# A change to a kernel

A Trainium2 kernel in raw Bass. Each change is traced through the code before it is run; then its result is given, and at the end why.

## The inputs

The reference program's inputs, by name, type and shape:

~~~text
x: float32 [6250, 128]
src: int32 [106250]
dst: int32 [106250]
edge_attr_20: float32 [106250, 20]
edge_weight: float32 [106250]
L0_gnn_phi_w1: float32 [3, 256, 256]
L0_gnn_phi_b1: float32 [3, 256]
L0_gnn_phi_w2: float32 [3, 256, 128]
L0_gnn_phi_b2: float32 [3, 128]
L0_gnn_psi_w1: float32 [3, 128, 256]
L0_gnn_psi_b1: float32 [3, 256]
L0_gnn_psi_w2: float32 [3, 256, 128]
L0_gnn_psi_b2: float32 [3, 128]
L0_gnn_proj_w: float32 [128, 128]
L0_gnn_proj_b: float32 [128]
L1_gnn_W_in2f: float32 [128, 128]
L1_gnn_W_f1: float32 [20, 128]
L1_gnn_b_f1: float32 [128]
L1_gnn_W_f2: float32 [128, 128]
L1_gnn_b_f2: float32 [128]
L1_gnn_W_o1: float32 [128, 128]
L1_gnn_b_o1: float32 [128]
L1_gnn_W_o2: float32 [128, 128]
L1_gnn_b_o2: float32 [128]
~~~

## The kernel

This version passes the check below. Parts that the changes do not touch are left out, as marked.

~~~python
import numpy as np
import concourse.bass as bass
from concourse import mybir
from contextlib import ExitStack
F32 = mybir.dt.float32
BF16 = mybir.dt.bfloat16
I32 = mybir.dt.int32
ALU = mybir.AluOpType
ACT = mybir.ActivationFunctionType
P = 128
NODES, EDGES, D, H, RBF, LAYERS = 6250, 106250, 128, 256, 20, 3
TILES = 4
GROUP = TILES * P
UNROLL = 4
GROUPS = -(-EDGES // (GROUP * UNROLL)) * UNROLL
AHEAD = 4
TABLE = (GROUPS + AHEAD) * TILES
WIN = 42
WIN3 = 3 * WIN
CHUNK = 512
CHUNKS = -(-NODES // CHUNK)
NPAD = CHUNK * CHUNKS
CT = CHUNK // P
NB = -(-NODES // P)
STEP = 8
STEPS = GROUPS * TILES // STEP
CLEARS = STEPS
TAIL = CLEARS - NB
PER_CHUNK = STEPS // CHUNKS
SLOTS = 6
SORTED = -(-(GROUPS + NB) // SLOTS) * SLOTS
assert CLEARS >= NB + SORTED - GROUPS
SPARE = SORTED + NB
ROW = D + 1
LOG2 = float(np.log(2.0))
EPS = 1e-5
EDGE_TILES = GROUPS * TILES
FULL_TILES, REST = NODES // P, NODES % P
def build(nc, xT, xN, src, dst, rcut, fT, phi_w1, phi_b1, phi_w2, phi_b2, psi_w1, psi_b1, psi_w2,
          psi_b2, psi_b2_last, proj_w, proj_b, w_in2f, w_f1, b_f1, w_f2, b_f2, w_o1, b_o1, w_o2, b_o2, out):
    ctx = ExitStack()
    with ctx:
        def sb(name, shape, dt=F32):
            return ctx.enter_context(nc.sbuf_tensor(name, shape, dt))
        def ps(name, shape, dt=F32):
            return ctx.enter_context(nc.psum_tensor(name, shape, dt))
        def sem(name):
            return ctx.enter_context(nc.semaphore(name))
        B_d = [nc.dram_tensor(f"B_table{l}", [NPAD, H], F32, kind="Internal").ap() for l in range(LAYERS)]
        A3_d = [nc.dram_tensor(f"A_table{l}", [NPAD * 3, H], BF16, kind="Internal").ap() for l in range(LAYERS)]
        hf3_d = nc.dram_tensor("filter_table", [NPAD * 3, D], BF16, kind="Internal").ap()
        hf_edge_d = nc.dram_tensor("filter_rows_by_edge", [EDGE_TILES * P, D], F32, kind="Internal").ap()
        sorted_d = nc.dram_tensor("sorted_messages", [(SPARE + NB) * GROUP, ROW], F32, kind="Internal").ap()
# ... lines 54 to 62 left out
        pw = sb("pw", [P, D])
        pb_col = sb("pb_col", [P, 1])
# ... lines 65 to 92 left out
        G = sb("G", [P, UNROLL, TILES * H])
# ... lines 94 to 97 left out
        M = sb("M", [P, 2, TILES * H])
        S = sb("S", [P, 3, P])
        agg = sb("agg", [P, 3, NPAD])
        inv = sb("inv", [P, NPAD])
        hT = sb("hT", [P, NPAD])
# ... lines 103 to 114 left out
        xres = G[:, 2, CHUNK:2 * CHUNK]
        h_b = G[:, 3, 0:CHUNK]
# ... lines 117 to 134 left out
        def part(n, dt=F32):
            at = taken[0]
            taken[0] += n
            assert taken[0] <= 2 * NPAD
            words = zone[:, at:at + n]
            return words if dt == F32 else words.bitcast(dt)
# ... lines 141 to 170 left out
        PX = ps("PX", [P, 4, 512])
        PO = ps("PO", [P, 2, 512])
        PT = ps("PT", [P, 2, 512])
# ... lines 174 to 202 left out
        s_M = sem("messages_ready")
        s_seg = sem("messages_summed")
        s_S = sem("sums_copied")
        s_back = sem("sums_transposed")
        s_acc = sem("agg_added")
        s_zero = sem("agg_zeroed")
        s_z = sem("z_ready")
        s_t = sem("vector_step")
        s_m = sem("mean_ready")
        s_u = sem("u_ready")
        s_ur = sem("u_relu")
        s_v = sem("v_ready")
        s_x0 = sem("x_chunk_copied")
        s_r = sem("psi_relu_ready")
        s_inv = sem("inverse_counts")
        s_h = sem("h_ready")
        s_tp = sem("table_product")
        s_bev = sem("B_rows_copied")
        s_at = sem("A_split_step")
        s_am = sem("A_two_parts")
        s_lo = sem("A_third_part")
        s_store = [sem(f"table_stored{i}") for i in range(2)]
        s_xres = sem("x_rows_in")
        s_y = sem("y_ready")
        s_var = sem("variances_ready")
        s_std = sem("std_ready")
        s_x1 = sem("x1_ready")
        s_x1p = sem("x1_transposed")
        s_x1T = sem("x1T_copied")
        s_keep = sem("features_kept")
        s_nx = sem("x1_normed")
        s_bn = sem("statistics_step")
        s_nt = sem("newton_step")
        s_ot = sem("output_vector_step")
        s_hf = sem("hf_product")
        s_hs = sem("hf_split_step")
# ... lines 239 to 270 left out
        s_o1 = sem("o1_ready")
        s_oa = sem("o_act_step")
        s_osp = sem("o_softplus")
        s_o2 = sem("o2_ready")
        s_oy = sem("residual_added")
# ... lines 276 to 278 left out
        N_W = 24
        block = ctx.enter_context(nc.Block())
        def any_outside(eng):
            eng.wait_ge(s_os, 6)
            return eng.value_load(outside_i[0:1, 0:1], min_val=0, max_val=P * TABLE) > 0
        chunk = lambda k: bass.ds(k * CHUNK, CHUNK)
        @block.sync
        def _(sp):
            sp.dma_start(src_t[:, :], src).then_inc(s_tab, 16)
            sp.dma_start(G[:, 0, 0:TABLE].bitcast(I32), dst).then_inc(s_tab, 16)
            sp.dma_start(hT[:, :], xT).then_inc(s_tab, 16)
            loads = [
                (w1[:, :, 0:H], phi_w1[:, 0:P, :].rearrange("l p f -> p l f")),
# ... lines 292 to 323 left out
            def stored(eng, n):
                for half in range(2):
                    eng.wait_ge(s_store[half], (n + 1) * CHUNKS * 32)
            def load_window(l, g, u):
                c = l * GROUPS + g
                if not (isinstance(c, int) and c < UNROLL):
                    sp.wait_ge(s_X, c - UNROLL + 1)
                b = sp.value_load(base_i[0:1, bass.ds(g, 1)], min_val=0, max_val=NODES)
                table, width = (A3_d[l], H) if l < LAYERS else (hf3_d, D)
                sp.dma_start(A3[:, u, 0:width], table[bass.ds(b * 3, WIN3), :]).then_inc(s_win[u], 16)
            with nc.allow_non_contiguous_dma(reason="rows of a table"):
# ... lines 335 to 353 left out
                def load_x_rows(k):
                    sp.dma_start(xres.rearrange("p (t d) -> p t d", d=D),
                                 xN[chunk(k), :].rearrange("(t p) d -> p t d", p=P)).then_inc(s_xres, 16)
                load_x_rows(0)
                with sp.Fori(1, CHUNKS, 1) as k:
# ... lines 359 to 366 left out
                def load_f(i, u):
                    g = i * UNROLL + u
                    if not (isinstance(g, int) and g < UNROLL):
                        sp.wait_ge(s_Z, g - UNROLL + 1)
                    sp.dma_start(fbuf[:, u, :], fT[:, bass.ds(g * GROUP, GROUP)]).then_inc(s_f[u], 16)
# ... lines 372 to 387 left out
                def load_rows(i, u):
                    g = i * SLOTS + u
                    if not (isinstance(g, int) and g < SLOTS):
                        sp.wait_ge(s_seg1, g - SLOTS + 1)
                    sp.dma_start(sorted_rows[:, u, :, :], sorted_d[bass.ds(g * GROUP, GROUP), :].rearrange(
                        "(t p) w -> p t w", p=P)).then_inc(s_row[u], 16)
# ... lines 394 to 409 left out
        def _(pool):
# ... lines 411 to 436 left out
            def third_part(n, k):
                for half in range(2):
                    q = (n * CHUNKS + k) * 2 + half
                    pool.wait_ge(s_am, q + 1)
                    pool.tensor_tensor(out=A3st[:, half, :, 2, :], in0=Ar, in1=A3st[:, half, :, 1, :],
                                       op=ALU.subtract).then_inc(s_lo, 1)
            def rows_in_out(l, i):
                for u in range(UNROLL):
# ... lines 445 to 452 left out
                    for j in range(TILES):
                        at = bass.IndirectOffsetOnAxis(ap=idx[:, u * TILES + j:u * TILES + j + 1], axis=0)
                        if l < LAYERS:
                            pool.indirect_dma_start(
                                out=G[:, u, j * H:(j + 1) * H], out_offset=None, in_=B_d[l][:, :], in_offset=at,
                                bounds_check=last_row, oob_is_err=False).then_inc(s_G[u], 16)
                        else:
                            pool.indirect_dma_start(
                                out=sorted_d[:, :], out_offset=at, in_=rows[:, u, j, :], in_offset=None,
                                bounds_check=last_row, oob_is_err=False).then_inc(s_G[u], 16)
            with pool.Fori(0, CHUNKS, 1) as k:
                third_part(0, k)
            for l in range(LAYERS):
# ... lines 466 to 470 left out
                with pool.If(any_outside(pool)):
# ... lines 472 to 474 left out
                    with pool.Fori(0, EDGE_TILES, 1) as t:
                        pool.wait_ge(s_far_idx, l * EDGE_TILES + t + 2)
                        pool.reg_add(last_row, row_before, 1)
                        pool.indirect_dma_start(
                            out=far_B, out_offset=None, in_=B_d[l][:, :],
                            in_offset=bass.IndirectOffsetOnAxis(ap=far_i[:, 2:3], axis=0),
                            bounds_check=last_row, oob_is_err=False).then_inc(s_far_rows[l], 16)
                        pool.indirect_dma_start(
                            out=far_A3.rearrange("p c f -> p (c f)"), out_offset=None,
                            in_=A3_d[l].rearrange("(n c) f -> n (c f)", c=3),
                            in_offset=bass.IndirectOffsetOnAxis(ap=far_i[:, 1:2], axis=0),
                            bounds_check=last_row, oob_is_err=False).then_inc(s_far_rows[l], 16)
                if l < LAYERS - 1:
                    with pool.Fori(0, CHUNKS, 1) as k:
                        pool.wait_ge(s_z, l * CHUNKS + k + 1)
                        pool.tensor_copy(agg[:, 0, chunk(k)], zeros[:, 0:1].to_broadcast([P, CHUNK])).then_inc(s_zero, 1)
                        pool.tensor_copy(agg[:, 1, chunk(k)], zeros[:, 0:1].to_broadcast([P, CHUNK])).then_inc(s_zero, 1)
                        third_part(l + 1, k)
            with pool.Fori(0, CHUNKS, 1) as k:
                pool.wait_ge(s_z, (LAYERS - 1) * CHUNKS + k + 1)
                pool.tensor_copy(agg[:, 0, chunk(k)], zeros[:, 0:1].to_broadcast([P, CHUNK])).then_inc(s_zero, 1)
            pool.iota(iota_t, pattern=[[1, SORTED]], base=0, channel_multiplier=0,
                      allow_small_or_imprecise_dtypes=True).then_inc(s_zero, 1)
            pool.memset(zero_rows, 0.0).then_inc(s_zero, 1)
            def mask_prefixes(k, first=False):
                for n in range(PER_CHUNK):
                    at = k * PER_CHUNK + n
                    pool.wait_ge(s_ps, at + 1)
                    if not (first and n < 2):
                        pool.wait_ge(s_pick, at - 1)
                    pool.tensor_tensor(out=picked[:, n % 2, :, :], in0=one_bucket[:, n % 4, :, :],
                                       in1=prefix[:, n % 2, :].unsqueeze(1).to_broadcast([P, STEP, NB]),
                                       op=ALU.mult).then_inc(s_mul, 1)
                pool.wait_ge(s_hs, 3 * k + 3)
                pool.tensor_tensor(out=H3st[:, :, 2, :], in0=xres_t, in1=H3st[:, :, 1, :],
                                   op=ALU.subtract).then_inc(s_hlo, 1)
            mask_prefixes(0, first=True)
            with pool.Fori(1, CHUNKS, 1) as k:
                mask_prefixes(k)
            pool.wait_ge(s_clear, 16 * CLEARS)
            with pool.If(any_outside(pool)):
                pool.wait_ge(s_xres, 32 * CHUNKS)
                with pool.Fori(0, EDGE_TILES, 1) as t:
                    pool.wait_ge(s_far_idx, LAYERS * EDGE_TILES + t + 2)
                    pool.reg_add(last_row, row_before, 1)
                    pool.indirect_dma_start(
                        out=far_hf3.rearrange("p c f -> p (c f)"), out_offset=None,
                        in_=hf3_d.rearrange("(n c) f -> n (c f)", c=3),
                        in_offset=bass.IndirectOffsetOnAxis(ap=far_i[:, 1:2], axis=0),
                        bounds_check=last_row, oob_is_err=False).then_inc(s_far_rows[LAYERS], 16)
            pool.reg_mov(row_before, (SPARE + NB) * GROUP - 2)
            rows_in_out(LAYERS, 0)
# ... lines 527 to 529 left out
        def _(act):
# ... lines 531 to 533 left out
            def copy_B(n, k):
                for half in range(2):
                    q = (n * CHUNKS + k) * 2 + half
                    act.wait_ge(s_at, 3 * q + 1)
                    if not (isinstance(q, int) and q < 2):
                        act.wait_ge(s_store[half], (n * CHUNKS + k) * 32)
                    act.activation(Bst[:, half, :, :], tab_bank[half][:, :, H:2 * H], ACT.Copy).then_inc(s_bev, 1)
            def hotT_copy(c, s):
                act.wait_ge(s_tr, c + 1)
                if not (isinstance(c, int) and c < 2):
                    act.wait_ge(s_X, c - 1)
                act.activation(hotT[:, s, :], PTb[s][0:WIN3, 0:GROUP], ACT.Copy).then_inc(s_hotT, 1)
            def copy_sums(l, c, s):
                n = 3 if l == 0 else 2
                act.wait_ge(s_seg, c + 1)
                if not (isinstance(c, int) and c < 1):
                    act.wait_ge(s_back, c)
                act.activation(S[0:WIN, 0:n, :], PO[0:WIN, s, 0:n * P].rearrange("w (h f) -> w h f", h=n),
                               ACT.Copy).then_inc(s_S, 1)
            def edge_step(l, g, u, behind=True):
                c = l * GROUPS + g
                if behind:
                    copy_sums(l, c - 2, u % 2)
                hotT_copy(c + 1, (u + 1) % 2)
                act.wait_ge(s_add, c + 1)
                act.activation(M[:, u % 2, :], M[:, u % 2, :], ACT.Relu).then_inc(s_M, 1)
            def node_step(l, k, first=False):
                kk = l * CHUNKS + k
                act.wait_ge(s_u, kk + 1)
                act.activation(u_b[:, 0, :], PX[:, 1, :], ACT.Relu, bias=c1_col[:, l, 0:1]).then_inc(s_ur, 1)
                act.activation(u_b[:, 1, :], PX[:, 2, :], ACT.Relu, bias=c1_col[:, l, 1:2]).then_inc(s_ur, 1)
                if l < LAYERS - 1 and not first:
                    if l == 0:
                        keep(k - 1)
                    copy_B(l + 1, k - 1)
            def keep(k):
                act.wait_ge(s_h, k + 1)
                act.activation(hT[:, chunk(k)], h_b, ACT.Copy).then_inc(s_keep, 1)
            act.wait_ge(s_tab, 48)
            act.activation(h_b, hT[:, 0:CHUNK], ACT.Copy).then_inc(s_x0, 1)
            act.wait_ge(s_tp, 2)
            act.activation(h_b, hT[:, CHUNK:2 * CHUNK], ACT.Copy).then_inc(s_x0, 1)
            copy_B(0, 0)
            with act.Fori(1, CHUNKS - 1, 1) as k:
                act.wait_ge(s_tp, 2 * k + 2)
                act.activation(h_b, hT[:, bass.ds((k + 1) * CHUNK, CHUNK)], ACT.Copy).then_inc(s_x0, 1)
                copy_B(0, k)
            copy_B(0, CHUNKS - 1)
            hotT_copy(0, 0)
            for l in range(LAYERS):
# ... lines 584 to 588 left out
                for n in (2, 1):
                    copy_sums(l, (l + 1) * GROUPS - n, n % 2)
                node_step(l, 0, first=True)
                with act.Fori(1, CHUNKS, 1) as k:
                    node_step(l, k)
# ... lines 594 to 601 left out
            act.wait_ge(s_zero, 3 + (2 * LAYERS - 1) * CHUNKS)
            def copies_of_chunk(k, first=False):
                act.wait_ge(s_x1p, k + 1)
                act.activation(m_b, PX[:, 0, :], ACT.Copy).then_inc(s_x1T, 1)
                for n in range(PER_CHUNK):
                    at = k * PER_CHUNK + n
                    act.wait_ge(s_pre, at + 1)
                    if not (first and n < 2):
                        act.wait_ge(s_mul, at - 1)
                    act.activation(prefix[:, n % 2, :], PX[:, 3, 0:NB], ACT.Copy).then_inc(s_ps, 1)
                    to = act.value_load(zero_list[0:1, bass.ds(at, 1)], min_val=0, max_val=SPARE + NB - 1)
                    act.dma_start(sorted_d[bass.ds(to * GROUP, GROUP), :].rearrange("(t p) w -> p t w", p=P),
                                  zero_rows.unsqueeze(1).to_broadcast([P, TILES, ROW])).then_inc(s_clear, 16)
            copies_of_chunk(0, first=True)
            with act.Fori(1, CHUNKS, 1) as k:
                copies_of_chunk(k)
            def softplus_parts(c, s):
                act.wait_ge(s_Z, c + 1)
                act.activation(a_b, PX[:, s, :], ACT.Abs, bias=bf1_col[:, 0:1]).then_inc(s_abs, 1)
                act.wait_ge(s_abs, c + 1)
                act.activation(e_b, a_b, ACT.Exp, scale=-1.0).then_inc(s_exp, 1)
                act.wait_ge(s_exp, c + 1)
                if not (isinstance(c, int) and c < 1):
                    act.wait_ge(s_sp, c)
                act.activation(l_b, e_b, ACT.Ln, bias=1.0).then_inc(s_ln, 1)
            def filter_step(i, u, far=False):
                g = i * UNROLL + u
                hotT_copy(LAYERS * GROUPS + g + 1, (u + 1) % 2)
                act.wait_ge(s_X, LAYERS * GROUPS + g + 1)
                if not (isinstance(g, int) and g < 2):
                    act.wait_ge(s_prod, g - 1)
                if far:
                    if not (isinstance(g, int) and g < 1):
                        act.wait_ge(s_xj, g)
                    act.dma_start(xj_far.rearrange("p (t d) -> p t d", d=D),
                                  hf_edge_d[bass.ds(g * GROUP, GROUP), :].rearrange(
                                      "(t p) d -> p t d", p=P)).then_inc(s_far_xj, 16)
                    act.wait_ge(s_far_xj, (g + 1) * 16)
                    act.activation(xj_b[:, u % 2, :], xj_far, ACT.Copy).then_inc(s_xj, 1)
                else:
                    act.activation(xj_b[:, u % 2, :], PO[:, u % 2, :], ACT.Copy).then_inc(s_xj, 1)
                softplus_parts(g + 1, (u + 1) % 2)
            act.wait_ge(s_place, 1)
            softplus_parts(0, 0)
            with act.If(any_outside(act)):
                act.wait_ge(s_far_out, 16 * EDGE_TILES)
                for u in range(UNROLL):
                    filter_step(0, u, far=True)
                with act.Fori(1, GROUPS // UNROLL, 1) as i:
                    for u in range(UNROLL):
                        filter_step(i, u, far=True)
            with act.Else():
                for u in range(UNROLL):
                    filter_step(0, u)
                with act.Fori(1, GROUPS // UNROLL, 1) as i:
                    for u in range(UNROLL):
                        filter_step(i, u)
            with act.Fori(0, CHUNKS, 1) as k:
                act.wait_ge(s_o1, k + 1)
                act.activation(m_b, PX[:, 0, :], ACT.Abs, bias=bo1_col[:, 0:1]).then_inc(s_oa, 1)
                act.wait_ge(s_oa, 3 * k + 1)
                act.activation(t_b, m_b, ACT.Exp, scale=-1.0).then_inc(s_oa, 1)
                act.wait_ge(s_oa, 3 * k + 2)
                act.activation(xres, t_b, ACT.Ln, bias=1.0).then_inc(s_oa, 1)
            act.wait_ge(s_var, 2)
            act.activation(std[:, :], veps[:, :], ACT.Sqrt).then_inc(s_std, 1)
        @block.tensor
        def _(pe):
            pe.wait_ge(s_w, 16 * (N_W + 1))
            pe.wait_ge(s_pool0, 14)
            pe.wait_ge(s_c, 3)
            last = pe.matmul(PX[:, 0, 0:GROUPS + AHEAD], first_row[:, :], dst_f[:, 0:TABLE:TILES],
                             start=True, stop=True).then_inc(s_bb, 1)
            pe.wait_ge(s_os, 5)
            pe.matmul(PX[:, 1, 0:1], ones[:, :], outside[:, :], start=True, stop=True).then_inc(s_osum, 1)
            def tables(n, k):
                if n == 0:
                    pe.wait_ge(s_x0, k + 1)
                else:
                    pe.wait_ge(s_h, (n - 1) * CHUNKS + k + 1)
                for half in range(2):
                    q = (n * CHUNKS + k) * 2 + half
                    if not (isinstance(q, int) and q < 2):
                        pe.wait_ge(s_bev, q - 1)
                        pe.wait_ge(s_am, q - 1)
                    for t in range(2):
                        mm = pe.matmul(tab_bank[half][:, t, :],
                                       h_b[:, (2 * half + t) * P:(2 * half + t + 1) * P],
                                       w1[:, n, :], start=True, stop=True)
                    mm.then_inc(s_tp, 1)
            def transposes(c, s):
                pe.wait_ge(s_hot, c + 1)
                if not (isinstance(c, int) and c < 2):
                    pe.wait_ge(s_hotT, c - 1)
                for j in range(TILES):
                    mm = pe.transpose(PTb[s][0:WIN3, j * P:(j + 1) * P], hot3[:, s, j, :], ident_b[:, :])
                mm.then_inc(s_tr, 1)
            def sum_messages(l, c, s, u4):
                pe.wait_ge(s_M, c + 1)
                if not (isinstance(c, int) and c < 2):
                    pe.wait_ge(s_acc, c - 1)
                for j in range(TILES):
                    mm = pe.matmul(PO[0:WIN, s, 0:H], hot[:, u4, j, :], M[:, s, j * H:(j + 1) * H],
                                   start=(j == 0), stop=(j == TILES - 1))
                if l == 0:
                    for j in range(TILES):
                        mm = pe.matmul(PO[0:WIN, s, H:H + P], hot[:, u4, j, :].bitcast(BF16)[:, 1::2],
                                       ones_b[:, :], start=(j == 0), stop=(j == TILES - 1))
                mm.then_inc(s_seg, 1)
            def sums_back(l, c, s):
                pe.wait_ge(s_S, c + 1)
                for h in range(3 if l == 0 else 2):
                    mm = pe.matmul(PO[:, s, 3 * P + h * WIN:3 * P + (h + 1) * WIN], S[:, h, :],
                                   ident[:, 0:WIN], start=True, stop=True)
                mm.then_inc(s_back, 1)
            def edge_step(l, i, u, first=False, behind=True):
                c = l * GROUPS + i * UNROLL + u
                pe.wait_ge(s_hotT, c + 1)
# ... lines 720 to 724 left out
                                   hotT[:, u % 2, j * P:(j + 1) * P], A3[:, u, :], start=True, stop=True)
                mm.then_inc(s_X, 1)
                transposes(c + 1, (u + 1) % 2)
                if behind:
                    sums_back(l, c - 2, u % 2)
                if not first:
                    sum_messages(l, c - 1, (u - 1) % 2, (u - 1) % UNROLL)
            def edge_sums(l, k):
                for h in range(2):
                    mm = pe.matmul(PX[:, 0, :], w2[:, l, h, :], agg[:, h, chunk(k)], start=h == 0, stop=h == 1)
                mm.then_inc(s_z, 1)
            def node_step(l, k, first=False, last=False):
                kk = l * CHUNKS + k
                pe.wait_ge(s_m, kk + 1)
                if l == 0 and not first:
                    pe.wait_ge(s_h, k)
                for h in range(2):
                    mm = pe.matmul(PX[:, 1 + h, :], v1[:, l, h * P:(h + 1) * P], m_b, start=True, stop=True)
                mm.then_inc(s_u, 1)
                if not last:
                    edge_sums(l, k + 1)
                if l < LAYERS - 1 and not first:
                    tables(l + 1, k - 1)
                pe.wait_ge(s_ur, 2 * kk + 2)
                if l == 0:
                    pe.matmul(PX[:, 1, :], pw[:, :], hT[:, chunk(k)], start=True, stop=True)
                if l < LAYERS - 1:
                    for h in range(2):
                        mm = pe.matmul(PX[:, 3, :], v2[:, l, h, :], u_b[:, h, :], start=h == 0, stop=h == 1)
                else:
                    if not first:
                        pe.wait_ge(s_y, k)
                    for t in range(CT):
                        for h in range(2):
                            mm = pe.matmul(PX[:, 3, t * D:(t + 1) * D], u_b[:, h, t * P:(t + 1) * P],
                                           v2[:, l, h, :], start=h == 0, stop=h == 1)
                mm.then_inc(s_v, 1)
            pe.wait_ge(s_c, 6)
            pe.wait_ge(s_os, 6)
            tables(0, 0)
            with pe.Fori(1, CHUNKS, 1) as k:
# ... lines 766 to 769 left out
            for l in range(LAYERS):
                for u in range(UNROLL):
                    edge_step(l, 0, u, first=u == 0, behind=u >= 2)
                with pe.Fori(1, GROUPS // UNROLL, 1) as i:
                    for u in range(UNROLL):
# ... lines 775 to 793 left out
                edge_sums(l, 0)
                node_step(l, 0, first=True)
                with pe.Fori(1, CHUNKS - 1, 1) as k:
                    node_step(l, k)
# ... lines 798 to 805 left out
            def hidden(g, s, u4, step):
                pe.wait_ge(s_f[u4], (step + 1) * 16)
                if not (isinstance(g, int) and g < 2):
                    pe.wait_ge(s_abs, g - 1)
                    pe.wait_ge(s_q, g - 1)
                pe.matmul(PX[:, s, :], wf1[:, :], fbuf[:, u4, :], start=True, stop=True).then_inc(s_Z, 1)
# ... lines 812 to 818 left out
            def sort_step(n, s):
                pe.wait_ge(s_ob, n + 1)
                for t in range(STEP):
                    mm = pe.matmul(PX[:, 3, 0:NB], below[:, :], one_bucket[:, s, t, :],
                                   start=False, stop=True, skip_group_check=True)
                mm.then_inc(s_pre, 1)
                pe.wait_ge(s_ps, n + 1)
                for t in range(STEP):
                    mm = pe.matmul(PX[:, 3, 0:NB], not_below[:, :], one_bucket[:, s, t, :],
                                   start=False, stop=True, skip_group_check=True)
                mm.then_inc(s_cum, 1)
# ... lines 830 to 842 left out
            def filter_step(i, u):
                g = i * UNROLL + u
                c = LAYERS * GROUPS + g
                if u == UNROLL - 1:
                    hidden(g + 1, 0, 0, i + 1)
                else:
                    hidden(g + 1, (u + 1) % 2, u + 1, i)
                pe.wait_ge(s_hotT, c + 1)
                pe.wait_ge(s_win[u], (LAYERS * (GROUPS // UNROLL) + i + 1) * 16)
                if not (isinstance(g, int) and g < 2):
                    pe.wait_ge(s_xj, g - 1)
                    pe.wait_ge(s_prod, g - 1)
                for j in range(TILES):
                    mm = pe.matmul(PO[:, u % 2, j * D:(j + 1) * D], hotT[:, u % 2, j * P:(j + 1) * P],
                                   A3[:, u, 0:D], start=True, stop=True)
                mm.then_inc(s_X, 1)
                transposes(c + 1, (u + 1) % 2)
                pe.wait_ge(s_sp, g + 1)
                pe.matmul(PX[:, 2 + u % 2, :].rearrange("p (t d) -> p t d", d=D), ones_b[:, :],
                          bf2_3[:, :].unsqueeze(1).to_broadcast([P, TILES, D]),
                          start=True, stop=True, skip_group_check=True)
                for j in range(TILES):
                    mm = pe.matmul(PX[:, 2 + u % 2, j * D:(j + 1) * D], sp_b[:, u % 2, j * P:(j + 1) * P],
                                   wf2[:, :], start=False, stop=True, skip_group_check=True)
                mm.then_inc(s_Y, 1)
            hidden(0, 0, 0, 0)
# ... lines 869 to 876 left out
            def sum_sorted(i, u):
                g = i * SLOTS + u
                pe.wait_ge(s_hot128, g + 1)
                if not (isinstance(g, int) and g < 3):
                    pe.wait_ge(s_acc1, g - 2)
                for j in range(TILES):
                    mm = pe.matmul(PX[:, u % 3, 0:P], sorted_rows[:, u, j, 0:D], hot128[:, u % 2, j, :],
                                   start=(j == 0), stop=(j == TILES - 1))
                mm.then_inc(s_seg1, 1)
            for u in range(SLOTS):
                sum_sorted(0, u)
            with pe.Fori(1, SORTED // SLOTS, 1) as i:
                for u in range(SLOTS):
                    sum_sorted(i, u)
            pe.wait_ge(s_acc1, SORTED)
            def out_hidden(k):
                pe.matmul(PX[:, 0, :], wo1[:, :], agg[:, 0, chunk(k)], start=True, stop=True).then_inc(s_o1, 1)
            def out_product(k, first=False):
                pe.wait_ge(s_osp, k + 1)
                if not first:
                    pe.wait_ge(s_oy, k)
                for t in range(CT):
                    mm = pe.matmul(PX[:, 3, t * D:(t + 1) * D], sp_b[:, 0, t * P:(t + 1) * P], wo2[:, :],
                                   start=True, stop=True)
                mm.then_inc(s_o2, 1)
            out_hidden(0)
            pe.wait_ge(s_osp, 1)
            out_hidden(1)
            out_product(0, first=True)
            with pe.Fori(1, CHUNKS - 1, 1) as k:
                pe.wait_ge(s_osp, k + 1)
                out_hidden(k + 1)
                out_product(k)
            out_product(CHUNKS - 1)
        @block.vector
        def _(dve):
            dve.wait_ge(s_w, 16 * (N_W + 1))
            dve.wait_ge(s_tab, 48)
            dve.wait_ge(s_pool0, 14)
            dve.tensor_copy(dst_f[:, :], G[:, 0, 0:TABLE].bitcast(I32)).then_inc(s_c, 1)
            dve.tensor_tensor(out=w1[:, :, 0:H], in0=w1[:, :, 0:H], in1=w1[:, :, H:2 * H],
                              op=ALU.subtract).then_inc(s_c, 1)
            bf2_steps = [0]
            def after_bf2(ins):
                bf2_steps[0] += 1
                ins.then_inc(s_bf2, 1)
                dve.wait_ge(s_bf2, bf2_steps[0])
# ... lines 924 to 963 left out
            def far_indices(n, t, by_source=True):
                dve.wait_ge(s_far_dst, 16 * (n + 1))
                if by_source:
                    dve.tensor_copy(far_i[:, 2:3], src_t[:, bass.ds(t, 1)])
                dve.tensor_scalar(far_i[:, 1:2], far_i[:, 0:1], 0, None, ALU.max)
# ... lines 969 to 1012 left out
                def tile(t):
                    far_indices(LAYERS * EDGE_TILES + t, t, by_source=False)
                    dve.tensor_copy(far_f[:, 0:1], far_i[:, 0:1]).then_inc(s_far_idx, 1)
                    dve.wait_ge(s_far_rows[LAYERS], 16 * (t + 1))
                    if not (isinstance(t, int) and t < 1):
                        dve.wait_ge(s_far_out, 16 * t)
                    dve.tensor_tensor(out=far_hf, in0=far_hf3[:, 0, :], in1=far_hf3[:, 1, :],
                                      op=ALU.add).then_inc(s_far_step, 1)
                    dve.wait_ge(s_far_step, 5 * LAYERS * EDGE_TILES + t + 1)
                    dve.tensor_tensor(out=far_hf, in0=far_hf, in1=far_hf3[:, 2, :],
                                      op=ALU.add).then_inc(s_far_hf, 1)
                    dve.wait_ge(s_far_hf, t + 1)
# ... lines 1025 to 1045 left out
            def build_hot(c, g, s, u4, sums=True):
                if not (isinstance(c, int) and c < 2):
                    dve.wait_ge(s_tr, c - 1)
                if sums and not (isinstance(c, int) and c < UNROLL):
                    dve.wait_ge(s_seg, c - UNROLL + 1)
                for j in range(TILES):
                    col = dst_f[:, bass.ds(g * TILES + j, 1)]
                    if sums:
                        dve.tensor_scalar(hot[:, u4, j, :], iota1[:, :], col, None, ALU.is_equal)
                    last = dve.tensor_scalar(hot3[:, s, j, :], iota3[:, :], col, None, ALU.is_equal)
                last.then_inc(s_hot, 1)
            def accumulate(l, c, g, s):
                b = dve.value_load(base_i[0:1, bass.ds(g, 1)], min_val=0, max_val=NODES)
                dve.wait_ge(s_back, c + 1)
                if not (isinstance(c, int) and c < 1):
                    dve.wait_ge(s_acc, c)
                n = 3 if l == 0 else 2
                window = agg[:, 0:n, bass.ds(b, WIN)]
                dve.tensor_tensor(out=window, in0=window,
                                  in1=PO[:, s, 3 * P:3 * P + n * WIN].rearrange("p (h w) -> p h w", w=WIN),
                                  op=ALU.add).then_inc(s_acc, 1)
            def stage(g, u):
                dve.tensor_copy(idx[:, (u - 1) * TILES:(u + 1) * TILES],
                                src_t[:, bass.ds((g - 1 + UNROLL) * TILES, 2 * TILES)]).then_inc(s_idx, 1)
# ... lines 1070 to 1084 left out
            def statistics(k, n):
                for t in range(CT):
                    last = dve.bn_stats(st4[:, t, :], y_b[:, t * D:(t + 1) * D])
                last.then_inc(s_bn, 1)
                dve.wait_ge(s_bn, 2 * n + 1)
                dve.tensor_copy(stats[:, bass.ds(k * CT, CT), :], st4[:, :, :])
                dve.tensor_copy(inv[:, chunk(k)], y_b).then_inc(s_bn, 1)
                dve.wait_ge(s_bn, 2 * n + 2)
            def inverse_std(n):
# ... lines 1094 to 1117 left out
            def normalise(k, tiles):
                for t in range(tiles):
                    row = inv[:, bass.ds((k * CT + t) * D, D)]
                    last = dve.tensor_scalar(row, row, mean[:, bass.ds(k * CT + t, 1)],
                                             rstd[:, bass.ds(k * CT + t, 1)], ALU.subtract, ALU.mult)
                return last
            def means(l, k):
                kk = l * CHUNKS + k
                dve.wait_ge(s_z, kk + 1)
                dve.scalar_tensor_tensor(out=t_b, in0=agg[:, 2, chunk(k)], scalar=b2_col[:, l:l + 1],
                                         in1=PX[:, 0, :], op0=ALU.mult, op1=ALU.add).then_inc(s_t, 1)
                dve.wait_ge(s_t, 1 + kk + 1)
                dve.tensor_tensor(out=m_b, in0=t_b, in1=inv[:, chunk(k)], op=ALU.mult).then_inc(s_m, 1)
            def node_step(l, k, first=False, last=False):
                kk = l * CHUNKS + k
                if not last:
                    if l == 0:
                        dve.wait_ge(s_inv, k + 2)
                    means(l, k + 1)
                if l < LAYERS - 1:
                    if not first:
                        split_A(l + 1, k - 1)
                    if l == 0 and not (isinstance(k, int) and k >= CHUNKS - 2):
                        dve.reciprocal(inv[:, bass.ds((k + 2) * CHUNK, CHUNK)],
                                       inv[:, bass.ds((k + 2) * CHUNK, CHUNK)]).then_inc(s_inv, 1)
                    dve.wait_ge(s_v, kk + 1)
                    dve.tensor_scalar(r_b, PX[:, 3, :], c2_col[:, l:l + 1], 0.0, ALU.add, ALU.max).then_inc(s_r, 1)
                    dve.wait_ge(s_r, kk + 1)
                    if l == 0:
                        if not first:
                            dve.wait_ge(s_keep, k)
                        dve.scalar_tensor_tensor(out=h_b, in0=PX[:, 1, :], scalar=pb_col[:, 0:1],
                                                 in1=r_b, op0=ALU.add, op1=ALU.add).then_inc(s_h, 1)
                    else:
                        dve.wait_ge(s_keep, CHUNKS)
                        dve.tensor_tensor(out=h_b, in0=hT[:, chunk(k)], in1=r_b, op=ALU.add).then_inc(s_h, 1)
                else:
                    dve.wait_ge(s_v, kk + 1)
                    dve.wait_ge(s_xres, 16 * (k + 1))
                    by_node = lambda b: b.rearrange("p (t d) -> p t d", d=D)
                    dve.tensor_tensor(out=by_node(r_b), in0=by_node(PX[:, 3, :]),
                                      in1=c2_bc[:, :].unsqueeze(1).to_broadcast([P, CT, D]),
                                      op=ALU.add).then_inc(s_r, 1)
                    dve.wait_ge(s_r, kk + 1)
                    dve.tensor_tensor(out=y_b, in0=r_b, in1=xres, op=ALU.add).then_inc(s_y, 1)
                    dve.wait_ge(s_y, k + 1)
                    statistics(k, k)
# ... lines 1165 to 1169 left out
            for l in range(LAYERS):
# ... lines 1171 to 1185 left out
                if l == 0:
                    for k in range(2):
                        dve.reciprocal(inv[:, chunk(k)], inv[:, chunk(k)]).then_inc(s_inv, 1)
                    dve.wait_ge(s_inv, 1)
                means(l, 0)
                node_step(l, 0, first=True)
                with dve.Fori(1, CHUNKS - 2, 1) as k:
                    node_step(l, k)
# ... lines 1194 to 1199 left out
            def x1_rows(k):
                normalise(k, CT).then_inc(s_nx, 1)
                dve.wait_ge(s_nx, k + 1)
                dve.tensor_copy(x_b, inv[:, chunk(k)]).then_inc(s_x1, 1)
            def first_part(k):
                dve.wait_ge(s_hf, k + 1)
                dve.wait_ge(s_xres, (CHUNKS + k) * 16)
                dve.tensor_copy(H3st[:, :, 0, :], hf).then_inc(s_hs, 1)
            def remainder(k):
                dve.wait_ge(s_hs, 3 * k + 1)
                dve.tensor_tensor(out=xres_t, in0=hf, in1=H3st[:, :, 0, :], op=ALU.subtract).then_inc(s_hs, 1)
            def second_part(k):
                dve.wait_ge(s_hs, 3 * k + 2)
                dve.tensor_copy(H3st[:, :, 1, :], xres_t).then_inc(s_hs, 1)
            def shifted_softplus(c, s):
                dve.wait_ge(s_abs, c + 1)
                if not (isinstance(c, int) and c < 1):
                    dve.wait_ge(s_sp, c)
                dve.tensor_scalar(q_b, PX[:, s, :], bf1_col[:, 0:1], 0.0, ALU.add, ALU.max).then_inc(s_q, 1)
                dve.wait_ge(s_q, c + 1)
                dve.wait_ge(s_ln, c + 1)
                if not (isinstance(c, int) and c < 2):
                    dve.wait_ge(s_Y, c - 1)
                dve.scalar_tensor_tensor(out=sp_b[:, s, :], in0=q_b, scalar=-LOG2, in1=l_b,
                                         op0=ALU.add, op1=ALU.add).then_inc(s_sp, 1)
            steps = [0]
            def after(ins):
                steps[0] += 1
                ins.then_inc(s_rt, 1)
                dve.wait_ge(s_rt, steps[0])
# ... lines 1230 to 1281 left out
            def build_buckets(n, s):
                if not (isinstance(n, int) and n < 4):
                    dve.wait_ge(s_cum, n - 3)
                    dve.wait_ge(s_mul, n - 3)
                dve.tensor_tensor(
                    out=one_bucket[:, s, :, :],
                    in0=bucket_b[:, bass.ds(n * STEP, STEP)].unsqueeze(2).to_broadcast([P, STEP, NB]),
                    in1=iota_bb.unsqueeze(1).to_broadcast([P, STEP, NB]),
                    op=ALU.is_equal).then_inc(s_ob, 1)
            def pick_places(n, s):
                dve.wait_ge(s_mul, n + 1)
                dve.tensor_reduce(out=place_f[:, bass.ds(n * STEP, STEP)], in_=picked[:, s, :, :],
                                  axis=mybir.AxisListType.X, op=ALU.add).then_inc(s_pick, 1)
            def steps_of_chunk(k, first=False, last=False):
                x1_rows(k)
                for n in range(PER_CHUNK):
                    at = k * PER_CHUNK + n
                    if not (last and n >= PER_CHUNK - 2):
                        build_buckets(at + 2, (n + 2) % 4)
                    if not (first and n == 0):
                        pick_places(at - 1, (n - 1) % 2)
                    if n == 3:
# ... lines 1304 to 1309 left out
            build_buckets(1, 1)
            steps_of_chunk(0, first=True)
            with dve.Fori(1, CHUNKS - 1, 1) as k:
                steps_of_chunk(k)
# ... lines 1314 to 1318 left out
            def filter_step(i, u):
                g = i * UNROLL + u
                c = LAYERS * GROUPS + g
                landed = (LAYERS * (GROUPS // UNROLL) + i) * TILES * 16
                if u % 2 == 0:
                    dve.wait_ge(s_G[u], landed)
                    dve.wait_ge(s_G[u + 1], landed)
                    dve.tensor_copy(idx[:, u * TILES:(u + 2) * TILES],
                                    place_i[:, bass.ds(g * TILES, 2 * TILES)]).then_inc(s_idx, 1)
                build_hot(c + 2, g + 2, u % 2, 0, sums=False)
                shifted_softplus(g + 1, (u + 1) % 2)
                dve.wait_ge(s_xj, g + 1)
                dve.wait_ge(s_Y, g + 1)
                for j in range(TILES):
                    t = bass.ds(g * TILES + j, 1)
                    dve.scalar_tensor_tensor(out=rows[:, u, j, 0:D], in0=xj_b[:, u % 2, j * D:(j + 1) * D],
                                             scalar=rcut_t[:, t], in1=PX[:, 2 + u % 2, j * D:(j + 1) * D],
                                             op0=ALU.mult, op1=ALU.mult)
                dve.tensor_copy(rows[:, u, :, D], loc_f[:, bass.ds(g * TILES, TILES)]).then_inc(s_prod, 1)
# ... lines 1338 to 1346 left out
            def sorted_step(i, u, behind=True):
                g = i * SLOTS + u
                dve.wait_ge(s_row[u], 16 * (i + 1))
                if not (isinstance(g, int) and g < 2):
                    dve.wait_ge(s_seg1, g - 1)
                dve.tensor_tensor(out=hot128[:, u % 2, :, :],
                                  in0=iota_t[:, 0:P].unsqueeze(1).to_broadcast([P, TILES, P]),
                                  in1=sorted_rows[:, u, :, D:ROW].to_broadcast([P, TILES, P]),
                                  op=ALU.is_equal).then_inc(s_hot128, 1)
                if behind:
                    add_sorted(g - 2, (u - 2) % 3)
            def add_sorted(g, s):
                b = dve.value_load(node_base[0:1, bass.ds(g, 1)], min_val=0, max_val=NB * P)
                dve.wait_ge(s_seg1, g + 1)
                if not (isinstance(g, int) and g < 1):
                    dve.wait_ge(s_acc1, g)
                window = agg[:, 0, bass.ds(b, P)]
                dve.tensor_tensor(out=window, in0=window, in1=PX[:, s, 0:P], op=ALU.add).then_inc(s_acc1, 1)
            for u in range(SLOTS):
                sorted_step(0, u, behind=u >= 2)
            with dve.Fori(1, SORTED // SLOTS, 1) as i:
                for u in range(SLOTS):
                    sorted_step(i, u)
            add_sorted(SORTED - 2, 1)
            add_sorted(SORTED - 1, 2)
            def out_softplus(k, first=False):
                dve.wait_ge(s_oa, 3 * k + 1)
                dve.tensor_scalar(r_b, PX[:, 0, :], bo1_col[:, 0:1], 0.0, ALU.add, ALU.max).then_inc(s_ot, 1)
                dve.wait_ge(s_ot, k + 1)
                dve.wait_ge(s_oa, 3 * k + 3)
                if not first:
                    dve.wait_ge(s_o2, k)
                dve.scalar_tensor_tensor(out=sp_b[:, 0, :], in0=r_b, scalar=-LOG2, in1=xres,
                                         op0=ALU.add, op1=ALU.add).then_inc(s_osp, 1)
            def out_rows(k):
                dve.wait_ge(s_o2, k + 1)
                yk = y_b.rearrange("p (t d) -> p t d", d=D)
                dve.tensor_tensor(out=y_b, in0=inv[:, chunk(k)], in1=PX[:, 3, :], op=ALU.add).then_inc(s_oy, 1)
                dve.wait_ge(s_oy, k + 1)
                dve.tensor_tensor(out=yk, in0=yk, in1=bo2_bc[:, :].unsqueeze(1).to_broadcast([P, CT, D]),
                                  op=ALU.add).then_inc(s_y2, 1)
                dve.wait_ge(s_y2, k + 1)
                statistics(k, CHUNKS + k)
            out_softplus(0, first=True)
            with dve.Fori(1, CHUNKS, 1) as k:
                out_softplus(k)
# ... lines 1393 to 1398 left out
def kernel(**inputs):
# ... lines 1400 to 1404 left out
    def edge_table(v, pad):
        whole = _np.full(GROUPS * GROUP, pad, v.dtype)
        whole[:EDGES] = v
        t = whole.reshape(GROUPS * TILES, P).T
        return _np.ascontiguousarray(_np.concatenate([t, t[:, :AHEAD * TILES]], axis=1))
# ... lines 1410 to 1428 left out
    }
    nc = _bacc.Bacc("TRN2", target_bir_lowering=False, num_devices=1)
    arrays, args = {}, {}
    for name, v in laid.items():
        arrays[f"in_{name}"] = v
        args[name] = nc.dram_tensor(f"in_{name}", v.shape, _mybir.dt.from_np(v.dtype), kind="ExternalInput").ap()
    args["out"] = nc.dram_tensor("out_0", (NODES, D), _mybir.dt.float32, kind="ExternalOutput").ap()
# ... lines 1436 to 1439 left out
~~~

## The check

Each version is built for the chip and then run in the instruction-level simulator with its race detector on. The run must end, and the outputs must be finite and agree with the reference within bounds. A version can fail by a data race, a semaphore race, a deadlock, NaN or inf, wrong values, a read of memory that it has not written, or a refusal by the build. The simulator fills memory that was never written with NaN and refuses most reads of bytes that still belong to an earlier tile. The race detector takes semaphore waits and drains, with what follows from them, as order. Queue order serves between TensorE's matmuls and transposes, except in the row-tile case below; on another engine it does not order a compute instruction's write after an earlier compute instruction's read, whatever the distance. It also counts as data races, when nothing orders them, two engines on one PSUM bank and 32-partition quadrant, reads included; two matmuls from different row tiles of one tiling mode into one bank and quadrant; and two Pool instructions in which different Q7 cores both read or both write the same 16 partitions, the cores being counted from each operand's start partition. A wait on an engine's compute instruction covers its earlier compute instructions. Most reads of SBUF or PSUM bytes last written under another tensor's name are refused, padding included.

## Change 1, to the kernel above

~~~diff
--- before.py
+++ after.py
@@ -215,6 +215,8 @@
         s_x0 = sem("x_chunk_copied")
         s_r = sem("psi_relu_ready")
         s_inv = sem("inverse_counts")
+        s_pr = sem("residual_projected")
+        s_prc = sem("projection_copied")
         s_h = sem("h_ready")
         s_tp = sem("table_product")
         s_bev = sem("B_rows_copied")
@@ -562,6 +564,11 @@
                 act.wait_ge(s_u, kk + 1)
                 act.activation(u_b[:, 0, :], PX[:, 1, :], ACT.Relu, bias=c1_col[:, l, 0:1]).then_inc(s_ur, 1)
                 act.activation(u_b[:, 1, :], PX[:, 2, :], ACT.Relu, bias=c1_col[:, l, 1:2]).then_inc(s_ur, 1)
+                if l == 0:
+                    act.wait_ge(s_pr, k + 1)
+                    if not first:
+                        act.wait_ge(s_h, k)
+                    act.activation(xres, PX[:, 1, :], ACT.Copy).then_inc(s_prc, 1)
                 if l < LAYERS - 1 and not first:
                     if l == 0:
                         keep(k - 1)
@@ -656,13 +663,18 @@
                 with act.Fori(1, GROUPS // UNROLL, 1) as i:
                     for u in range(UNROLL):
                         filter_step(i, u)
-            with act.Fori(0, CHUNKS, 1) as k:
+            def out_softplus_parts(k, first=False):
                 act.wait_ge(s_o1, k + 1)
                 act.activation(m_b, PX[:, 0, :], ACT.Abs, bias=bo1_col[:, 0:1]).then_inc(s_oa, 1)
                 act.wait_ge(s_oa, 3 * k + 1)
                 act.activation(t_b, m_b, ACT.Exp, scale=-1.0).then_inc(s_oa, 1)
                 act.wait_ge(s_oa, 3 * k + 2)
+                if not first:
+                    act.wait_ge(s_osp, k)
                 act.activation(xres, t_b, ACT.Ln, bias=1.0).then_inc(s_oa, 1)
+            out_softplus_parts(0, first=True)
+            with act.Fori(1, CHUNKS, 1) as k:
+                out_softplus_parts(k)
             act.wait_ge(s_var, 2)
             act.activation(std[:, :], veps[:, :], ACT.Sqrt).then_inc(s_std, 1)
         @block.tensor
@@ -737,17 +749,17 @@
                 kk = l * CHUNKS + k
                 pe.wait_ge(s_m, kk + 1)
                 if l == 0 and not first:
-                    pe.wait_ge(s_h, k)
+                    pe.wait_ge(s_prc, k)
                 for h in range(2):
                     mm = pe.matmul(PX[:, 1 + h, :], v1[:, l, h * P:(h + 1) * P], m_b, start=True, stop=True)
                 mm.then_inc(s_u, 1)
                 if not last:
                     edge_sums(l, k + 1)
+                pe.wait_ge(s_ur, 2 * kk + 2)
+                if l == 0:
+                    pe.matmul(PX[:, 1, :], pw[:, :], hT[:, chunk(k)], start=True, stop=True).then_inc(s_pr, 1)
                 if l < LAYERS - 1 and not first:
                     tables(l + 1, k - 1)
-                pe.wait_ge(s_ur, 2 * kk + 2)
-                if l == 0:
-                    pe.matmul(PX[:, 1, :], pw[:, :], hT[:, chunk(k)], start=True, stop=True)
                 if l < LAYERS - 1:
                     for h in range(2):
                         mm = pe.matmul(PX[:, 3, :], v2[:, l, h, :], u_b[:, h, :], start=h == 0, stop=h == 1)
@@ -900,11 +912,13 @@
                                    start=True, stop=True)
                 mm.then_inc(s_o2, 1)
             out_hidden(0)
-            pe.wait_ge(s_osp, 1)
+            pe.wait_ge(s_oa, 1)
+            pe.wait_ge(s_ot, 1)
             out_hidden(1)
             out_product(0, first=True)
             with pe.Fori(1, CHUNKS - 1, 1) as k:
-                pe.wait_ge(s_osp, k + 1)
+                pe.wait_ge(s_oa, 3 * k + 1)
+                pe.wait_ge(s_ot, k + 1)
                 out_hidden(k + 1)
                 out_product(k)
             out_product(CHUNKS - 1)
@@ -1146,7 +1160,8 @@
                     if l == 0:
                         if not first:
                             dve.wait_ge(s_keep, k)
-                        dve.scalar_tensor_tensor(out=h_b, in0=PX[:, 1, :], scalar=pb_col[:, 0:1],
+                        dve.wait_ge(s_prc, k + 1)
+                        dve.scalar_tensor_tensor(out=h_b, in0=xres, scalar=pb_col[:, 0:1],
                                                  in1=r_b, op0=ALU.add, op1=ALU.add).then_inc(s_h, 1)
                     else:
                         dve.wait_ge(s_keep, CHUNKS)
@@ -1370,6 +1385,8 @@
             add_sorted(SORTED - 2, 1)
             add_sorted(SORTED - 1, 2)
             def out_softplus(k, first=False):
+                if not first:
+                    dve.wait_ge(s_osp, k)
                 dve.wait_ge(s_oa, 3 * k + 1)
                 dve.tensor_scalar(r_b, PX[:, 0, :], bo1_col[:, 0:1], 0.0, ALU.add, ALU.max).then_inc(s_ot, 1)
                 dve.wait_ge(s_ot, k + 1)
~~~

### Trace

**1. Hunks in order.**
- Two semaphores, `s_pr` and `s_prc`.
- ACT `node_step`, `l == 0`: waits for `s_pr`, waits for `s_h` unless first, then copies `PX[:, 1, :]` into `xres` and increments `s_prc`.
- ACT output loop becomes `out_softplus_parts`, chunk 0 peeled, with `s_osp >= k` before the `Ln` into `xres`.
- PE `node_step`: the `s_h >= k` wait becomes `s_prc >= k`; the `s_ur` wait and the `pw` matmul move ahead of `tables`; that matmul increments `s_pr`.
- PE output stage: `s_osp` before `out_hidden` becomes `s_oa` plus `s_ot`.
- DVE `node_step`: waits `s_prc >= k + 1`, and `in0` becomes `xres`.
- DVE `out_softplus`: adds `s_osp >= k` unless first.

CHUNKS is 13.

**2. Operands and sizes.** `xres` is `G[:, 2, 512:1024]`, 512 fp32 words. `PX[:, 1, :]` is one 2 KiB bank. ACT may read PSUM and write SBUF. The DVE instruction now has two SBUF inputs, `xres` and `r_b`. `xres` starts at partition 0 and `pb_col` is a full `[P, 1]` column. No new tensor is allocated. Two more semaphores stay small against the 256 on the core, of which some are reserved; the exact total is partly left out.

**3. Who writes `xres` before DVE reads it?** Chunk 0: PE issues `pw` after `s_ur >= 2`, raising `s_pr` to 1; ACT waits for 1, copies, and `s_prc` becomes 1; DVE waits for 1. Chunk 6: `s_pr >= 7`, then `s_prc` 7, then DVE. Chunk 12: 13 and 13. The read follows the write under the same G storage.

**4. Is the rewrite of `xres` ordered after the DVE read?** ACT at chunk k waits `s_h >= k`. In layer 0, `s_h` becomes k when chunk k-1's `scalar_tensor_tensor` ends, and that is the reader. Chunk 0 has no predecessor there, but G was last used by layer 0's edge work. ACT's `edge_step` waits `s_add >= c + 1`, and the later `s_pr` chain passes through DVE's `means`, so the edge adds are behind it. The adds' own lines are left out.

After chunk 12, layer 1 gathers overwrite G. They need rows of the layer 1 tables, whose last product waits `s_h >= 13` in `tables`; the exact gather gates are partly left out. Whether another alias of these G words exists among the omitted definitions is not shown and cannot be decided here.

**5. Bank `PX[:, 1]`.** ACT reads it for `u_b`, and `s_ur >= 2 * kk + 2` precedes `pw`. ACT then reads the projection. The next `v1` matmul into the bank is at chunk k+1, behind `s_prc >= k + 1`, which closes that. DVE no longer touches the bank. Layer 1's PE work follows `s_h`, and DVE's `s_h` for chunk 12 followed `s_prc >= 13`.

**6. What did the removed PE wait `s_h >= k` also protect?** `PX[:, 3]` is read by DVE into `r_b` at chunk k-1 and rewritten by `v2` at chunk k. `s_prc >= k` does not cover that read, because ACT's copy may run before DVE reaches `r_b`. The suspicion is real for that wait alone. However, `tables(1, k - 1)` runs before `v2` and waits `s_h >= (n - 1) * CHUNKS + k + 1` with n = 1 and argument k-1, which is `s_h >= k`. At k = 1 that is 1; at k = 12 it is 12. DVE's `s_h` comes after its `s_r` wait, so `PX[:, 3]` has been read. The order is restored one line later, before the bank is written. `PX[:, 2]` is covered by the earlier `s_ur` wait on chunk k-1.

**7. Other buffers touched by the reorder.** `h_b` is written by DVE at chunk k while `tables(1, k - 1)` reads the old one. DVE waits `s_v >= kk + 1`, and `v2` follows `tables` on PE. The TensorE page states that matmuls complete in program order, so this closes. ACT's read in `keep` is closed by `s_keep >= k`. `u_b` is rewritten after `s_u`, which covers the previous `v2`. `m_b` is rewritten after `s_z` of `edge_sums(k + 1)`, issued after `v1`. `hT` chunk k-1 is overwritten by `keep` after `s_h >= k`, hence after `s_v` and the earlier `pw` on that chunk.

**8. Can layer 0 cycle?** At chunk 1 PE waits `s_m >= 2`, produced by DVE's `means(0, 1)` early in its chunk 0 step, and `s_prc >= 1`, produced without DVE's chunk 0 result. PE then issues `v1`, `edge_sums(2)`, waits `s_ur >= 4`, issues `pw` (`s_pr` 2), and only then waits `s_h >= 1` in `tables`. DVE's chunk 0 needs `s_v >= 1` and `s_prc >= 1`, both already possible. ACT's copy at chunk 1 needs `s_pr >= 2` and `s_h >= 1`, neither depending on `copy_B(1, 0)`, which it runs afterwards. DVE's chunk 1 `split_A(1, 0)` needs that `tables` product, which does not wait for ACT's copy of chunk 1. Middle trips repeat this. In layer 1 the `s_ur` move makes PE wait for ACT's `u_b` before `tables`; ACT then depends only on `copy_B` of an older chunk. The last-trip calls are partly left out.

**9. Output stage, `PX[:, 0]`.** Readers at chunk k are ACT's `Abs` (`s_oa` 3k+1) and DVE's `r_b` (`s_ot` k+1). PE waits for both before `out_hidden(k + 1)`: 1 and 1, then 4 and 2, and at k = 11, 34 and 12. DVE waits for `s_oa` before its read, so the two readers do not collide.

**10. Output scratch buffers, now that ACT may run a chunk ahead.** `Abs` of k+1 overwrites `m_b`; its reader `Exp` of k was waited on through `s_oa >= 3 * k + 2`. Does `Exp` of k+1 overwrite `t_b` while `Ln` of k reads it? ACT waits `s_oa >= 3k + 4`, which needs the `Ln` increment 3k+3 as well. `Ln` of k+1 overwrites `xres` after `s_osp >= k + 1`. All increments of `s_oa` come from ACT, whose queue is strict FIFO on the PSUM page, and the checker's rule lets a wait cover earlier instructions. Thus DVE's `s_oa >= 3 * k + 3` still means `Ln` of k. `r_b` rewritten at k+1 follows `s_osp >= k + 1`, its last read. `sp_b` keeps `s_o2 >= k`.

**11. Output cycle check.** Chunk 1: `out_hidden(1)` needs only chunk 0's `Abs` and `r_b`. ACT's `Ln` of 1 needs `s_osp >= 1`, which DVE gives from chunk 0. DVE's chunk 1 needs `s_o2 >= 1`; PE reaches `out_product(0)` after `out_hidden(1)` with `s_osp >= 1`. At k = 1 PE's `s_oy >= 1` comes from `out_rows(0)`, whose call lies in omitted lines and is unchanged.

**12. Weighing.** No printed line leaves a race, cycle or unwritten read. The riskiest access is `v2` into `PX[:, 3]` after the weakened wait, closed by the `s_h` wait in `tables`. The new use of `xres` is closed by `s_prc` and `s_h`. Residual doubt rests on omitted aliases of G. The forecast is a pass.

Verdict before the run: it passes the check (chance of passing: 86 in 100).

### Result

The version passed the check.

## Why change 1 passed

A near version failed with a data race:

~~~text
RaceCondition: Single-core race (core 0)
WRITE(G) without proper synchronization with prior op READ(G) which is DVE instruction #10482, but this WRITE is only synchronized with DVE instructions through #10481.
Prior Instruction I-8225 : DVE TensorScalarPtr wait:S[o_act_step]>=3 out=[dt.float32@agg_set+10752:[[19968, 128], [1, 512]]] in=[dt.float32@G_set+2048:[[4096, 128], [1, 512]], -0.6931471805599453, dt.float32@G_set+2560:[[4096, 128], [1, 512]]] op0=AluOpType.add reverse0=False op1=AluOpType.add reverse1=False apply_transpose=False is_tensor_scalar_addr=False is_scalar_tensor_tensor=True is_tensor_tensor_scan=False negate_second_output=False  update:S[o_softplus]++1
[cut]
~~~

From that version to this one:

~~~diff
--- before.py
+++ after.py
@@ -1386,4 +1386,6 @@
             add_sorted(SORTED - 1, 2)
             def out_softplus(k, first=False):
+                if not first:
+                    dve.wait_ge(s_osp, k)
                 dve.wait_ge(s_oa, 3 * k + 1)
                 dve.tensor_scalar(r_b, PX[:, 0, :], bo1_col[:, 0:1], 0.0, ALU.add, ALU.max).then_inc(s_ot, 1)
~~~

The output stage could most easily have broken at DVE's rewrite of `r_b`. Before the change, PE waited on `s_osp` before `out_hidden(k + 1)`, so the chain `s_o1`, `Abs`, `s_oa` carried completion of the `sp_b` instruction of chunk k to DVE's next `tensor_scalar`. The change lets PE go on after `s_oa` and `s_ot`; `s_ot` marks only the write of `r_b`, not its later read. The added `dve.wait_ge(s_osp, k)` restores that order.

The near version lacks just that wait. Its message gives the prior reader: the `scalar_tensor_tensor` that waits `o_act_step>=3` (chunk 0) and increments `o_softplus`, reading G at 2048 (`r_b`, its `in0`) and 2560 (`xres`). It is #10482, while the write is ordered only through #10481. That fits the `s_ot` instruction just before it.

The printed part of the message does not name the writer. Likely it is chunk 1's `tensor_scalar` into `r_b`, since ACT's `Ln` into `xres` already waits on `s_osp`.

The deciding rule is the checker's: queue order outside TensorE does not order a compute instruction's write after an earlier compute instruction's read. The Trainium skill says VectorE's queue is strict FIFO, but also that the drain after a VectorE instruction does not make a same-engine read after a write safe; of a write after a read, the case here, nothing was run on a chip.

The trace in hindsight. The forecast was right. Step 10 decided it: "`r_b` rewritten at k+1 follows `s_osp >= k + 1`, its last read." That is the wait the near version lacked.

Step 5's "DVE no longer touches the bank" holds only for `node_step`: `shifted_softplus` reads `PX[:, s, :]` with s = 1, and `add_sorted` reads it too. Step 8's "ACT then depends only on `copy_B` of an older chunk" omits `act.wait_ge(s_u, kk + 1)`, which PE has already supplied. Step 6's "one line later" is loose: between the `s_prc` wait and `tables` stand the `v1` matmuls, `edge_sums`, the `s_ur` wait and the `pw` matmul, none of which writes `PX[:, 3]`.

Step 12 ranked `v2` into `PX[:, 3]` as riskiest, above the `r_b` rewrite.

Steps 4, 8 and 11 rested partly on left-out lines; the pass settles in the simulator the doubts about G's aliases, the gather gates and the last-trip calls.

To carry over. When a wait on another engine is moved from a consumer's semaphore to an earlier one, check which same-engine rewrites relied on the old chain, here the next chunk's write of a scratch buffer after its last read.
